# A change to a kernel

A Trainium2 kernel in raw Bass. Each change is traced through the code before it is run; then its result is given, and at the end why.

## The inputs

The reference program's inputs, by name, type and shape:

~~~text
L0_attn_x: float32 [4, 512, 256]
L0_attn_norm1_w: float32 [256]
L0_attn_wq: float32 [256, 128]
L0_attn_wk: float32 [256, 128]
L0_attn_wv: float32 [256, 256]
L0_attn_w_ig: float32 [256, 8]
L0_attn_b_ig: float32 [8]
L0_attn_w_fg: float32 [256, 8]
L0_attn_b_fg: float32 [8]
L0_attn_w_og: float32 [256, 256]
L0_attn_mh_w: float32 [256]
L0_attn_w_out: float32 [256, 256]
L0_attn_norm2_w: float32 [256]
L0_attn_w_gate: float32 [256, 1024]
L0_attn_w_up: float32 [256, 1024]
L0_attn_w_down: float32 [1024, 256]
L0_ffn_Wg: float32 [704, 256]
L0_ffn_Wu: float32 [704, 256]
L0_ffn_Wd: float32 [256, 704]
L0_ffn_Wr: float32 [8, 256]
L0_ffn_Ag: float32 [8, 16, 256]
L0_ffn_Bg: float32 [8, 704, 16]
L0_ffn_Au: float32 [8, 16, 256]
L0_ffn_Bu: float32 [8, 704, 16]
L0_ffn_Ad: float32 [8, 16, 704]
L0_ffn_Bd: float32 [8, 256, 16]
L1_attn_weight_qkv: float32 [768, 256]
L1_attn_weight_out: float32 [256, 256]
L1_ffn_w_gate: float32 [256, 1024]
L1_ffn_w_up: float32 [256, 1024]
L1_ffn_w_down: float32 [1024, 256]
~~~

## The kernel

This version passes the check below. Parts that the changes do not touch are left out, as marked.

~~~python
import concourse.bass as bass
from concourse import mybir
from contextlib import ExitStack
fp32 = mybir.dt.float32
fp32r = mybir.dt.float32r
ALU = mybir.AluOpType
ACT = mybir.ActivationFunctionType
AX = mybir.AxisListType
P = 128
B, S, D = 4, 512, 256
C = S // P
KD = D // P
# ... lines 13 to 23 left out
NF = FF // P
# ... lines 25 to 156 left out
def mlstm_phase(nc, g, src, after, following):
# ... lines 158 to 221 left out
    TANH, U, HALF, LN, G_COPIED = range(1, 6)
# ... lines 223 to 782 left out
    def _(dve):
# ... lines 784 to 892 left out
        def gate_rows():
            i, f = slice(0, R), slice(R, 2 * R)
            dve.wait_ge(act_rows, U)
# ... lines 896 to 996 left out
class Hidden:
    def __init__(self, nc, g, name, units, ring, rows, m, gate_up):
# ... lines 999 to 1006 left out
        self.down = g.counted(name + "_down", units, ring)
# ... lines 1008 to 1024 left out
    def act_hi(self, act, i, u):
        act.wait_ge(self.hidden.sem, self.hidden.at(i, u + 1))
        self.nc.scalar.activation(self.unit(i, u)[0], self.product(i, u), ACT.Copy).then_inc(self.hi.sem, 1)
    def dve_hidden(self, dve, i, u, up):
        r = slice(0, self.rows(u))
        dve.wait_ge(self.silu.sem, self.silu.at(i, u + 1))
        dve.wait_ge(self.down.sem, self.down.at(i, u + 1 - self.slots))
        self.nc.vector.tensor_tensor(out=self.product(i, u), in0=self.s[u % 2][r, :], in1=up[r, :], op=ALU.mult).then_inc(self.hidden.sem, 1)
    def dve_lo(self, dve, i, u):
        hi, lo = self.unit(i, u)
        dve.wait_ge(self.hi.sem, self.hi.at(i, u + 1))
        self.nc.vector.tensor_tensor(out=lo, in0=self.product(i, u), in1=f32(hi), op=ALU.subtract).then_inc(self.lo.sem, 1)
class Opening:
    def __init__(self, nc, g, fetch):
# ... lines 1039 to 1067 left out
        piece("down", g.ffn_w, at[5], FFN_DOWN)
# ... lines 1069 to 1087 left out
                last = product(self.nc, self.g.bank[2 * u + n], cut(self.pgu, slice(None), u, k, n), cut(self.yT, slice(None), k), k == 0, k == KD - 1)
        last.then_inc(self.gate_up.sem, 1)
    def turn_y(self, pe):
        pe.wait_ge(self.y_ready.sem, self.y_ready.at(0, C))
        for k in range(KD):
            for c in range(C):
                last = self.nc.tensor.transpose(self.bank(k)[:, c * P:(c + 1) * P], self.ys[:, c, k * P:(k + 1) * P], self.g.ident[:, :])
            last.then_inc(self.yT_t.sem, 1)
    def squares(self, act):
        for c in range(C):
            if c:
                act.wait_ge(self.squared.sem, self.squared.at(0, c))
            self.nc.scalar.activation(self.junk[:, :], self.g.xnf[:, c * D:(c + 1) * D], ACT.Square, accum_out=self.g.y_sq[:, c:c + 1]).then_inc(self.squared.sem, 1)
    def high_y(self, act):
        for k in range(KD):
            act.wait_ge(self.yT_t.sem, self.yT_t.at(0, k + 1))
            self.nc.scalar.activation(self.yT[0][:, k, :], self.bank(k)[:, :], ACT.Copy, scale=self.g.norm2_col[:, k:k + 1]).then_inc(self.yT_hi.sem, 1)
    def root(self, pool):
        pool.wait_ge(self.ms_ready.sem, self.ms_ready.at(0, 1))
        self.nc.gpsimd.tensor_tensor(out=self.g.y_rs[:, :], in0=self.g.y_ms[:, :], in1=self.g.minus_half[:, 0:C], op=ALU.pow).then_inc(self.powed.sem, 1)
    def mean_square(self, dve):
        dve.wait_ge(self.squared.sem, self.squared.at(0, C))
        self.nc.vector.tensor_scalar(out=self.g.y_ms[:, :], in0=self.g.y_sq[:, :], scalar1=1.0 / D, scalar2=1e-6, op0=ALU.mult, op1=ALU.add).then_inc(self.ms_ready.sem, 1)
    def scale_y(self, act):
        act.wait_ge(self.powed.sem, self.powed.at(0, 1))
        for c in range(C):
            self.nc.scalar.activation(self.ys[:, c, :], self.g.xnf[:, c * D:(c + 1) * D], ACT.Copy, scale=self.g.y_rs[:, c:c + 1]).then_inc(self.y_ready.sem, 1)
    def low_y(self, dve):
        for k in range(KD):
            dve.wait_ge(self.yT_hi.sem, self.yT_hi.at(0, k + 1))
            self.nc.vector.scalar_tensor_tensor(out=self.yT[1][:, k, :], in0=self.bank(k)[:, :], scalar=self.g.norm2_col[:, k:k + 1],
                                                in1=f32(self.yT[0][:, k, :]), op0=ALU.mult, op1=ALU.subtract).then_inc(self.yT_lo.sem, 1)
def fused_phase(nc, g, opening, l1):
    bank, ident = g.bank, g.ident
    a = slice(None)
    part = lambda pair, at, n: (pair[0][:, at:at + n], pair[1][:, at:at + n])
    shaped = lambda pair, how, **sizes: (pair[0].rearrange(how, **sizes), pair[1].rearrange(how, **sizes))
    pgu = opening.pgu
    pwd = shaped(part(g.mlp_w, MLP_GATE_UP, MLP_DOWN), "p (u d) -> p u d", u=NF)
    at = opening.at
    wr = g.ffn_w[0][:, 0:FFN_ROUTER].rearrange("p (k e) -> p k e", k=KD)[:, :, 0:2 * E]
    wa = shaped(part(g.ffn_w, at[1], FFN_RANKS), "p (k n r) -> p k n r", k=KD, n=2)
    width = lambda b: min(P, F - b * P)
    wgu = [shaped(part(g.ffn_w, at[2] + b * KD * 2 * P, KD * 2 * width(b)), "p (k n f) -> p k n f", k=KD, n=2) for b in range(FB)]
    FULL = F - FT
    ups_at = at[3] + FULL + 2 * FT + FT
    wb = [[part(g.ffn_w, at[3] + b * P, P) for b in range(FB - 1)] + [part(g.ffn_w, at[3] + FULL, FT)],
          [part(g.ffn_w, ups_at + b * P, P) for b in range(FB - 1)] + [part(g.ffn_w, at[3] + FULL + FT, 2 * FT)]]
    both_of_last = part(g.ffn_w, at[2] + (FB - 1) * KD * 2 * P, KD * 2 * FT)
    both_of_last = shaped(both_of_last, "p (k f) -> p k f", k=KD)
    wad = shaped(part(g.ffn_w, at[4], FFN_SQUEEZE), "p (b r) -> p b r", b=FB)
    wd = shaped(part(g.ffn_w, at[5], FFN_DOWN), "p (b d) -> p b d", b=FB)
    wbd = part(g.ffn_w, at[6], FFN_BACK)
    splitting, known = opening.splitting, opening.known
    SPLIT = {0: ("mlp3",), 1: ("router", "ranks", "mlp4"), 2: ("mlp5",), 3: ("mlp_down4",), 4: ("mlp6",), 5: ("mlp7",), 6: ("base0",), 7: ("expand",), 8: ("down",), 9: ("squeeze",), 11: ("base2",), 12: ("back",)}
    SPLIT_NEXT = {15: (0, 2), 17: (2, 3), 19: (3, 4), 20: (4, 5), 21: (5, 6), 23: (6, 7)}
    def splits(u):
        return [(known[name] - 1, known[name]) for name in SPLIT.get(u, ())]
    yT = opening.yT
    m = Map(nc, g.FREE + 2 * 4 * KD * S)
    spread_at = m.at
    selx = m("f_selx", [P, 4, C * E * RK])
    bf16 = mybir.dt.bfloat16
    ident16 = g.ident16[:, :].bitcast(bf16)
    exact = [selx[:, n, 0:C * E * RK // 2].bitcast(bf16) for n in range(2)]
    over = Map(nc, spread_at)
    xs, ys = over("f_xs", [P, C, D]), over("f_ys", [P, C, D])
    lg = Map(nc, spread_at + 4 * C * D)("f_lg", [2 * E, S])
    op0 = [m.pair("f_op0", [P, S])]
    z = Map(nc, m.at).pair("f_z", [P, S])
    op0.append(m.pair("f_op1", [P, S]))
    xT = m.pair("f_xT", [P, KD, S])
    low = [m.pair(f"f_a{n}", [P, S]) for n in range(2)]
    mask = m("f_mask", [P, 2, S])
    small = [m(f"f_small{n}", [P, C * E]) for n in range(7)]
    tiny = [m(f"f_tiny{n}", [P, C]) for n in range(7)]
    sel = m("f_sel", [P, 4, C * E])
    junk = m("f_junk", [P, D])
    sq, ms, rs = g.y_sq, g.y_ms, g.y_rs
    minus_mean = m("f_minus_mean", [P, C])
# ... lines 1168 to 1174 stand in the diff
    squared, ms_ready, powed, y_ready = opening.squared, opening.ms_ready, opening.powed, opening.y_ready
    yT_t, yT_hi, yT_lo = opening.yT_t, opening.yT_hi, opening.yT_lo
    xs_ready, xT_t, xT_hi, xT_lo = (sg("f_" + n, 2) for n in ("xs", "xTt", "xThi", "xTlo"))
    lg_ready, lg_copied, lgT, centred, exped = (sg("f_" + n, 1) for n in ("lg", "lgc", "lgT", "cent", "exp"))
    a_done, a_hi, a_lo = sg("f_a", 2), sg("f_ahi", 2), sg("f_alo", 2)
    spread, mask_t, mask_in, ops = sg("f_spread", 4), sg("f_maskt", 4), sg("f_maskin", 2), [sg("f_ops1", 4), sg("f_ops2", 4)]
    zprod, zsum, zhi, zlo, experts_done = sg("f_zprod", 2), sg("f_zsum", 1), sg("f_zhi", 1), sg("f_zlo", 1), sg("f_experts", 1)
    both, acc_free, late_ready, late_done = sg("f_both", 1), sg("f_accfree", 2), sg("f_late", 1), sg("f_late_done", 2)
    NPRE, NLATE = 18, 11
    pre_sem, late_steps = g.sems("f_pre"), sg("f_late_steps", NLATE)
    side = lambda i, u: (i + u + (u >= TURN)) % 2
    packed = lambda u: rows(u) < P
    gate = lambda i, u: bank[2 * side(i, u)]
    up = lambda i, u: gate(i, u)[P // 2:P, :] if packed(u) else bank[2 * side(i, u) + 1]
    y_bank = lambda i, k: bank[2 * side(i - 1, TURN + 1) + k]
    turn_bank = low_bank = [bank[4], bank[5]]
    acc = [bank[6], bank[7]]
    assert side(B - 1, U - 2) == 0 and side(0, 0) == 0
    chunk = lambda c: slice(c * P, (c + 1) * P)
    tile_of = lambda i, c, n=1: slice((i * C + c) * D, (i * C + c + n) * D)
    tiles = lambda i: slice(i * C, (i + 1) * C)
    block = g.block
    @block.sync
    def _(sp):
        sp.wait_ge(hid.down.sem, hid.down.at(B - 1, NF))
        for n in range(len(l1.fetch.groups)):
            l1.fetch.issue(sp, n)
    @block.tensor
    def _(pe):
        pe.sem_inc(hid.down.sem, hid.down.credit)
        def known_weights(i, name):
            if i == 0:
                pe.wait_ge(splitting.low, known[name])
        def turn_y(i):
            pe.wait_ge(y_ready.sem, y_ready.at(i, C))
            pe.wait_ge(hid.hidden.sem, hid.hidden.at(i - 1, TURN - 1))
            for k in range(KD):
                for c in range(C):
                    last = nc.tensor.transpose(y_bank(i, k)[:, chunk(c)], ys[:, c, k * P:(k + 1) * P], ident[:, :])
                last.then_inc(yT_t.sem, 1)
        def turn_x(i):
            pe.wait_ge(xs_ready.sem, xs_ready.at(i, 2))
            if i:
                pe.wait_ge(zprod.sem, zprod.at(i - 1, 2))
            for k in range(KD):
                for c in range(C):
                    last = nc.tensor.transpose(turn_bank[k][:, chunk(c)], xs[:, c, k * P:(k + 1) * P], ident[:, :])
                last.then_inc(xT_t.sem, 1)
        def gates(i, u):
            b, t = order[u]
            w = P if b == "mlp" else width(b)
            pe.wait_ge(hid.hidden.sem, hid.hidden.at(i, u if u == TURN else u - 1))
            if u == TURN + 1 and i < B - 1:
                pe.wait_ge(yT_lo.sem, yT_lo.at(i + 1, KD))
            if b == "mlp":
                if t == 0:
                    pe.wait_ge(yT_lo.sem, yT_lo.at(i, KD))
                known_weights(i, f"mlp{t}")
            elif t == 0:
                known_weights(i, "base0" if b < 2 else "base2")
            elif b == 0:
                pe.wait_ge(ops[t - 1].sem, ops[t - 1].at(i, 4))
                known_weights(i, "expand")
            if packed(u):
                o = gate(i, u)
                if t == 0:
                    for k in range(KD):
                        last = product(nc, o[:, :], cut(both_of_last, a, k), cut(xT, a, k), k == 0, k == KD - 1)
                else:
                    for n in range(2):
                        last = product(nc, o[0:P if n else FT, :], wb[n][b], cut(op0[n] if t == 1 else low[n], a, a), False, True)
                last.then_inc(hid.gate_up.sem, 1)
                return
            for n, o in ((0, gate(i, u)), (1, up(i, u))):
                if t and b != "mlp":
                    last = product(nc, o[0:w, :], wb[n][b], cut(op0[n] if t == 1 else low[n], a, a), False, True)
                else:
                    for k in range(KD):
                        weights, x = (cut(pgu, a, t, k, n), yT) if b == "mlp" else (cut(wgu[b], a, k, n), xT)
                        last = product(nc, o[0:w, :], weights, cut(x, a, k), k == 0, k == KD - 1)
            last.then_inc(hid.gate_up.sem, 1)
        def down(i, u):
            b, t = order[u]
            h = hid.unit(i, u)
            pe.wait_ge(hid.lo.sem, hid.lo.at(i, u + 1))
            if b == "mlp" or t == 0:
                if u == 0 and i:
                    pe.wait_ge(acc_free.sem, acc_free.at(i - 1, 2))
                if b == "mlp":
                    known_weights(i, "mlp_down" if t < NF // 2 else "mlp_down4")
                    w = cut(pwd, a, t)
                else:
                    known_weights(i, "down")
                    w = cut(wd, a, b)
                for c in range(C):
                    o = acc[c // 2][:, c % 2 * D:(c % 2 + 1) * D]
                    if packed(u):
                        nc.tensor.matmul(o, hid.whole(i, u)[:, chunk(c)], w[0], start=False, stop=False, skip_group_check=True)
                        last = nc.tensor.matmul(o, hid.whole(i, u)[:, chunk(c)], w[1], start=False, stop=False, skip_group_check=True)
                    else:
                        last = product(nc, o, cut(h, a, chunk(c)), w, u == 0 and c % 2 == 0, False)
            else:
                if b == 0:
                    pe.wait_ge(mask_in.sem, mask_in.at(i, t))
                    known_weights(i, "squeeze")
                if packed(u):
                    nc.tensor.matmul(low_bank[t - 1][:, :], wad[0][:, b], hid.whole(i, u)[:, :], start=False, stop=False, skip_group_check=True)
                    last = nc.tensor.matmul(low_bank[t - 1][:, :], wad[1][:, b], hid.whole(i, u)[:, :], start=False, stop=True, skip_group_check=True)
                else:
                    last = product(nc, low_bank[t - 1][:, :], cut(wad, a, b), h, b == 0, False)
            last.then_inc(hid.down.sem, 1)
        def router_and_ranks(i):
            pe.wait_ge(xT_lo.sem, xT_lo.at(i, KD))
            known_weights(i, "ranks")
            for k in range(KD):
                for part in range(2):
                    last = nc.tensor.matmul(turn_bank[0][0:2 * E, :], wr[:, k], xT[part][:, k], start=k == 0 and part == 0, stop=k == KD - 1 and part == 1,
                                            skip_group_check=True)
            last.then_inc(lg_ready.sem, 1)
            ranks(i, 0)
        def ranks(i, n):
            if n:
                pe.wait_ge(a_lo.sem, a_lo.at(i, n))
            for k in range(KD):
                last = product(nc, turn_bank[1][:, :], cut(wa, a, k, n), cut(xT, a, k), k == 0, k == KD - 1)
            last.then_inc(a_done.sem, 1)
        def turn_router(i):
            pe.wait_ge(lg_copied.sem, lg_copied.at(i, 1))
            for c in range(C):
                last = nc.tensor.transpose(turn_bank[0][:, 2 * c * E:2 * (c + 1) * E], lg[:, chunk(c)], ident[0:2 * E, 0:2 * E])
            last.then_inc(lgT.sem, 1)
        def turn_mask(i, n):
            pe.wait_ge(spread.sem, spread.at(i, n + 1))
            if n == 1:
                pe.wait_ge(a_lo.sem, a_lo.at(i, 2))
            elif n >= 2:
                pe.wait_ge(ops[n - 2].sem, ops[n - 2].at(i, 4))
            for c in range(C):
                if n < 2:
                    last = nc.tensor.matmul(turn_bank[n][:, chunk(c)], exact[n][:, c * ER:(c + 1) * ER], ident16, start=True, stop=True)
                else:
                    last = nc.tensor.transpose(turn_bank[n % 2][:, chunk(c)], selx[:, n, c * ER:(c + 1) * ER], ident[:, :])
            last.then_inc(mask_t.sem, 1)
        def experts_back(i):
            pe.wait_ge(zlo.sem, zlo.at(i, 1))
            known_weights(i, "back")
            for c in range(C):
                last = product(nc, acc[c // 2][:, c % 2 * D:(c % 2 + 1) * D], cut(z, a, chunk(c)), cut(wbd, a, a), False, False)
            last.then_inc(experts_done.sem, 1)
        for i in range(B):
            for u in range(U):
                if i or u > 1:
                    gates(i, u)
                if u < 2 and i:
                    down(i - 1, U - 2 + u)
                elif u in (4, 5) and i:
                    down(i, 2 * u - 8)
                    down(i, 2 * u - 7)
                elif u >= (6 if i else 2):
                    down(i, u - 2)
                if u == 2:
                    turn_x(i)
                elif u == 3:
                    if i:
                        experts_back(i - 1)
                    router_and_ranks(i)
                elif u == 4:
                    turn_router(i)
                elif u == 5:
                    ranks(i, 1)
                elif u == 7:
                    turn_mask(i, 0)
                    turn_mask(i, 1)
                elif u == 9:
                    turn_mask(i, 2)
                elif u == 10:
# ... lines 1351 to 1359 stand in the diff
        def split(i, u):
            if i == 0:
                for first, end in splits(u):
                    splitting.split_high(act, first, end)
        def square(i, c):
            nc.scalar.activation(junk[:, :], g.xnf[:, tile_of(i, c)], ACT.Square, accum_out=sq[:, c:c + 1]).then_inc(squared.sem, 1)
        def squares(i, chunks):
            for c in chunks:
                act.wait_ge(squared.sem, squared.at(i, c))
                if c == 0:
                    act.wait_ge(ms_ready.sem, ms_ready.at(i - 1, 1))
                square(i, c)
        def high_y(i):
            for k in range(KD):
                act.wait_ge(yT_t.sem, yT_t.at(i, k + 1))
                nc.scalar.activation(yT[0][:, k, :], y_bank(i, k)[:, :], ACT.Copy, scale=g.norm2_col[:, k:k + 1]).then_inc(yT_hi.sem, 1)
        def high_x(i):
            for k in range(KD):
                act.wait_ge(xT_t.sem, xT_t.at(i, k + 1))
                nc.scalar.activation(xT[0][:, k, :], turn_bank[k][:, :], ACT.Copy).then_inc(xT_hi.sem, 1)
        def copy_router(i):
            act.wait_ge(lg_ready.sem, lg_ready.at(i, 1))
            nc.scalar.activation(lg[:, :], turn_bank[0][0:2 * E, :], ACT.Copy).then_inc(lg_copied.sem, 1)
        def high_ranks(i, n):
            act.wait_ge(a_done.sem, a_done.at(i, n + 1))
            nc.scalar.activation(low[n][0][:, :], turn_bank[1][:, :], ACT.Copy).then_inc(a_hi.sem, 1)
        def exponentials(i):
            act.wait_ge(centred.sem, centred.at(i, 1))
            nc.scalar.activation(small[1][:, :], small[0][:, :], ACT.Exp).then_inc(exped.sem, 1)
        def copy_mask(i, n):
            act.wait_ge(mask_t.sem, mask_t.at(i, n + 3))
            nc.scalar.activation(mask[:, n, :], turn_bank[n][:, :], ACT.Copy).then_inc(mask_in.sem, 1)
        def high_z(i):
            act.wait_ge(zsum.sem, zsum.at(i, 1))
# ... lines 1394 to 1405 stand in the diff
                        high_z(i - 1)
                    high_x(i)
                elif u == 3:
                    copy_router(i)
                    high_ranks(i, 0)
                elif u == 5:
                    high_ranks(i, 1)
                elif u == 6:
                    exponentials(i)
                elif u in (9, 10):
                    copy_mask(i, u - 9)
                elif u == TURN - 1 and i < B - 1:
                    high_y(i + 1)
                if u in (7, 8) and i < B - 1:
                    squares(i + 1, (2 * u - 14, 2 * u - 13))
                split(i, u)
                if i == B - 1:
                    l1.split_high(act, *SPLIT_NEXT.get(u, (0, 0)))
                    if u == U - 4:
                        act.wait_ge(late_done.sem, late_done.at(B - 2, 2))
                    if u in (U - 4, U - 3, U - 2):
                        l1.first.norm(act, u - U + 4)
        hid.act_hi(act, B - 1, U - 1)
        l1.first.high(act)
    @block.gpsimd
    def _(pool):
        def root(i):
            pool.wait_ge(ms_ready.sem, ms_ready.at(i, 1))
            nc.gpsimd.tensor_tensor(out=rs[:, :], in0=ms[:, :], in1=g.minus_half[:, 0:C], op=ALU.pow).then_inc(powed.sem, 1)
        def sum_x(i):
            pool.wait_ge(xs_ready.sem, xs_ready.at(i, 2))
            at = g.res[:, tile_of(i, 0, C)]
            nc.gpsimd.tensor_tensor(out=at, in0=at, in1=g.xnf[:, tile_of(i, 0, C)], op=ALU.add).then_inc(both.sem, 1)
        def late(i):
            pool.wait_ge(late_ready.sem, late_ready.at(i, 1))
            nc.gpsimd.tensor_tensor(out=g.late_rstd[:, tiles(i)], in0=vv[:, :], in1=g.minus_half[:, 0:C], op=ALU.pow).then_inc(late_done.sem, 1)
            pool.wait_ge(late_done.sem, late_done.at(i, 1))
            nc.gpsimd.tensor_tensor(out=g.late_shift[:, tiles(i)], in0=minus_mean[:, :], in1=g.late_rstd[:, tiles(i)], op=ALU.mult).then_inc(late_done.sem, 1)
        for i in range(B):
            if i:
                late(i - 1)
            sum_x(i)
            if i < B - 1:
                root(i + 1)
    @block.vector
    def _(dve):
        dve.sem_inc(hid.hidden.sem, hid.hidden.credit)
        per_token = lambda t: t[:, :].rearrange("p (c e) -> p c e", e=E)
        lg_parts = turn_bank[0][:, 0:2 * C * E].rearrange("p (c t e) -> p c e t", t=2, e=E)
        lgv = per_token(small[4])
        def split(i, u):
            if i == 0:
                for first, end in splits(u):
                    splitting.split_low(dve, first, end)
        def mean_square(i):
            dve.wait_ge(squared.sem, squared.at(i, C))
            nc.vector.tensor_scalar(out=ms[:, :], in0=sq[:, :], scalar1=1.0 / D, scalar2=1e-6, op0=ALU.mult, op1=ALU.add).then_inc(ms_ready.sem, 1)
        def scale_y(i):
            dve.wait_ge(powed.sem, powed.at(i, 1))
            dve.wait_ge(mask_t.sem, mask_t.at(i - 1, 4))
            for c in range(C):
                nc.vector.tensor_scalar(out=ys[:, c, :], in0=g.xnf[:, tile_of(i, c)], scalar1=rs[:, c:c + 1],
                                        scalar2=None, op0=ALU.mult).then_inc(y_ready.sem, 1)
        def norm_x(i, half):
            if i:
                dve.wait_ge(mask_t.sem, mask_t.at(i - 1, 4))
            for c in (2 * half, 2 * half + 1):
                last = nc.vector.tensor_scalar(out=xs[:, c, :], in0=g.res[:, tile_of(i, c)], scalar1=g.mean[:, i * C + c:i * C + c + 1],
                                               scalar2=g.roots[:, i, 0, c:c + 1], op0=ALU.subtract, op1=ALU.mult)
            last.then_inc(xs_ready.sem, 1)
        def low_y(i):
            for k in range(KD):
                dve.wait_ge(yT_hi.sem, yT_hi.at(i, k + 1))
                nc.vector.scalar_tensor_tensor(out=yT[1][:, k, :], in0=y_bank(i, k)[:, :], scalar=g.norm2_col[:, k:k + 1],
                                               in1=f32(yT[0][:, k, :]), op0=ALU.mult, op1=ALU.subtract).then_inc(yT_lo.sem, 1)
        def low_x(i):
            for k in range(KD):
                dve.wait_ge(xT_hi.sem, xT_hi.at(i, k + 1))
                nc.vector.tensor_tensor(out=xT[1][:, k, :], in0=turn_bank[k][:, :], in1=f32(xT[0][:, k, :]), op=ALU.subtract).then_inc(xT_lo.sem, 1)
        def low_ranks(i, n):
# ... lines 1486 to 1489 left out
            dve.wait_ge(w.sem, w.done())
            nc.vector.tensor_tensor(out=per_token(one_hot), in0=per_token(found), in1=expand(tiny[n][:, :], E), op=ALU.is_equal).then_inc(w.sem, w.one())
            dve.wait_ge(w.sem, w.done())
        def spread_out(n):
            wide = exact[n] if n < 2 else selx[:, n, :]
            nc.vector.tensor_copy(wide.rearrange("p (x r) -> p x r", r=RK), expand(sel[:, n, :], RK)).then_inc(spread.sem, 1)
        def first_expert(i, w):
            dve.wait_ge(lgT.sem, lgT.at(i, 1))
            nc.vector.tensor_reduce(out=lgv, in_=lg_parts, op=ALU.add, axis=AX.X).then_inc(w.sem, w.one())
            dve.wait_ge(w.sem, w.done())
            nc.vector.tensor_reduce(out=tiny[0][:, :], in_=lgv, op=ALU.max, axis=AX.X).then_inc(w.sem, w.one())
            dve.wait_ge(w.sem, w.done())
            nc.vector.tensor_tensor(out=per_token(small[0]), in0=lgv, in1=expand(tiny[0][:, :], E), op=ALU.subtract).then_inc(centred.sem, 1)
            dve.wait_ge(centred.sem, centred.at(i, 1))
            nc.vector.scalar_tensor_tensor(out=small[3][:, :], in0=small[0][:, :], scalar=0.0, in1=g.expert_rank[:, :], op0=ALU.is_equal, op1=ALU.mult).then_inc(w.sem, w.one())
            dve.wait_ge(w.sem, w.done())
            ranked_first(small[3], small[5], 3, w)
            nc.vector.scalar_tensor_tensor(out=small[2][:, :], in0=small[5][:, :], scalar=-3e38, in1=small[0][:, :], op0=ALU.mult, op1=ALU.add).then_inc(w.sem, w.one())
            nc.vector.tensor_scalar(out=sel[:, 0, :], in0=small[5][:, :], scalar1=2.0, scalar2=None, op0=ALU.mult).then_inc(w.sem, w.one())
            dve.wait_ge(w.sem, w.done())
            spread_out(0)
        def second_expert(i, w):
            nc.vector.tensor_reduce(out=tiny[4][:, :], in_=per_token(small[2]), op=ALU.max, axis=AX.X).then_inc(w.sem, w.one())
            dve.wait_ge(w.sem, w.done())
            nc.vector.tensor_tensor(out=per_token(small[3]), in0=per_token(small[2]), in1=expand(tiny[4][:, :], E), op=ALU.is_equal).then_inc(w.sem, w.one())
            dve.wait_ge(w.sem, w.done())
            nc.vector.tensor_tensor(out=small[4][:, :], in0=small[3][:, :], in1=g.expert_rank[:, :], op=ALU.mult).then_inc(w.sem, w.one())
            dve.wait_ge(w.sem, w.done())
            ranked_first(small[4], small[6], 5, w)
            nc.vector.scalar_tensor_tensor(out=sel[:, 1, :], in0=small[6][:, :], scalar=2.0, in1=sel[:, 0, :], op0=ALU.mult, op1=ALU.subtract).then_inc(w.sem, w.one())
            dve.wait_ge(w.sem, w.done())
            spread_out(1)
        def weigh(i, w):
            dve.wait_ge(exped.sem, exped.at(i, 1))
            nc.vector.tensor_reduce(out=tiny[1][:, :], in_=per_token(small[1]), op=ALU.add, axis=AX.X).then_inc(w.sem, w.one())
            dve.wait_ge(w.sem, w.done())
            nc.vector.reciprocal(out=tiny[2][:, :], in_=tiny[1][:, :]).then_inc(w.sem, w.one())
            dve.wait_ge(w.sem, w.done())
            nc.vector.tensor_tensor(out=per_token(small[2]), in0=per_token(small[1]), in1=expand(tiny[2][:, :], E), op=ALU.mult).then_inc(w.sem, w.one())
            dve.wait_ge(w.sem, w.done())
            nc.vector.tensor_tensor(out=sel[:, 2, :], in0=sel[:, 0, :], in1=small[2][:, :], op=ALU.mult).then_inc(w.sem, w.one())
            nc.vector.scalar_tensor_tensor(out=sel[:, 3, :], in0=small[6][:, :], scalar=2.0, in1=small[2][:, :], op0=ALU.mult, op1=ALU.mult).then_inc(w.sem, w.one())
            dve.wait_ge(w.sem, w.done())
            for n in (2, 3):
                spread_out(n)
        def operands(i, t):
            dve.wait_ge(mask_t.sem, mask_t.at(i, t + 1))
            for n in range(2):
                for part in range(2):
                    out = (op0 if t == 0 else low)[n][part]
                    nc.vector.tensor_tensor(out=out[:, :], in0=f32(low[n][part][:, :]), in1=turn_bank[t][:, :], op=ALU.mult).then_inc(ops[t].sem, 1)
        def weigh_experts(i):
            dve.wait_ge(hid.down.sem, hid.down.at(i, U))
            for t in range(2):
                nc.vector.tensor_tensor(out=mask[:, t, :], in0=low_bank[t][:, :], in1=mask[:, t, :], op=ALU.mult).then_inc(zprod.sem, 1)
            dve.wait_ge(zprod.sem, zprod.at(i, 2))
            nc.vector.tensor_tensor(out=mask[:, 0, :], in0=mask[:, 0, :], in1=mask[:, 1, :], op=ALU.add).then_inc(zsum.sem, 1)
        def low_z(i):
            dve.wait_ge(zhi.sem, zhi.at(i, 1))
            nc.vector.tensor_tensor(out=z[1][:, :], in0=mask[:, 0, :], in1=f32(z[0][:, :]), op=ALU.subtract).then_inc(zlo.sem, 1)
        def add(i):
            dve.wait_ge(both.sem, both.at(i, 1))
            dve.wait_ge(experts_done.sem, experts_done.at(i, 1))
            dve.wait_ge(hid.down.sem, hid.down.at(i, U))
            for n in range(2):
                at = g.res[:, tile_of(i, 2 * n, 2)]
                nc.vector.tensor_tensor(out=at, in0=acc[n][:, :], in1=at, op=ALU.add).then_inc(acc_free.sem, 1)
        def late_statistics(i):
            w = Steps(late_steps.sem, i, NLATE)
            for c in range(C):
                dve.wait_ge(acc_free.sem, acc_free.at(i, c // 2 + 1))
                nc.vector.bn_stats(out=st[:, c, :], in_=g.res[:, tile_of(i, c)]).then_inc(w.sem, w.one())
            dve.wait_ge(w.sem, w.done())
            if i:
                dve.wait_ge(late_done.sem, late_done.at(i - 1, 2))
            moments(nc, w, st, mean[:, :], var[:, :], tiny)
            nc.vector.tensor_scalar(out=minus_mean[:, :], in0=mean[:, :], scalar1=-1.0, scalar2=None, op0=ALU.mult).then_inc(w.sem, w.one())
            nc.vector.tensor_scalar(out=vv[:, :], in0=var[:, :], scalar1=1e-5, scalar2=None, op0=ALU.add).then_inc(late_ready.sem, 1)
            w.close("late statistics")
        nc.vector.tensor_copy(ident16, ident[:, :])
# ... lines 1570 to 1583 stand in the diff
                elif u == 2:
                    if i:
                        low_z(i - 1)
                    low_x(i)
                elif u == 3 and i:
                    add(i - 1)
                elif u == 4:
                    low_ranks(i, 0)
                    if i:
                        late_statistics(i - 1)
                elif u == 5:
                    first_expert(i, w)
                elif u == 6:
                    second_expert(i, w)
                    low_ranks(i, 1)
                elif u == 7:
                    weigh(i, w)
                    w.close("experts")
                elif u == 8:
                    operands(i, 0)
                elif u == 9:
                    operands(i, 1)
                elif u == TURN - 1 and i < B - 1:
                    low_y(i + 1)
                if i < B - 1:
                    if u == 10:
                        mean_square(i + 1)
                    elif u == 14:
                        scale_y(i + 1)
                    elif u in (15, 16):
                        norm_x(i + 1, u - 15)
                split(i, u)
                if i == B - 1:
                    l1.split_low(dve, *SPLIT_NEXT.get(u, (0, 0)))
        hid.dve_lo(dve, B - 1, U - 1)
        l1.first.low(dve)
    rest = Shared()
    rest.zprod, rest.zsum, rest.zhi, rest.zlo, rest.back, rest.back_added = zprod, zsum, zhi, zlo, experts_done, acc_free
    rest.mask_t, rest.both, rest.hid = mask_t, both, hid
    rest.stats, rest.late_done, rest.stat_steps = late_ready, late_done, late_steps
    rest.mask, rest.z, rest.wbd, rest.low_bank, rest.acc = mask, z, wbd, low_bank, acc
    return rest
def layer1_weights(nc, g, src):
    lo = Map(nc, g.W0)("l_lo", [P, L1_ALL], fp32r)
    raw = Map(nc, g.W0)("l_raw", [P, L1_ALL])
    at = Map(nc, g.W0 + 4 * L1_ALL)
    wqv, wo, wd = at("l_wqv", [P, KD, 3 * D], fp32r), at("l_wo", [P, KD, D], fp32r), at("l_wd", [P, 2, 4, D], fp32r)
    assert at.at <= g.W0 + 8 * MLP_ALL
    behind, ahead = Map(nc, at.at), Map(nc, g.F_HI)
    wgu = [[place(f"l_wgu{k}{n}", [P, 4, FF // 4], fp32r) for n in range(2)] for k, place in ((0, behind), (1, ahead))]
    assert KD == 2 and behind.at - at.at <= 4 * (FFN_ROUTER + FFN_RANKS + 3 * KD * 2 * P)
    a, b, c = L1_QKV, L1_QKV + L1_GATE_UP, L1_QKV + L1_GATE_UP + L1_OUT
    views = Shared()
    views.wqv = wqv, lo[:, 0:a].rearrange("p (k n) -> p k n", k=KD)
    views.wgu = wgu, lo[:, a:b].rearrange("p (k n j q) -> p k n j q", k=KD, n=2, j=4)
    views.wo = wo, lo[:, b:c].rearrange("p (k n) -> p k n", k=KD)
    views.wd = wd, lo[:, c:].rearrange("p (c j d) -> p c j d", c=2, j=4)
    fetch = Fetch(g.sems, "l", [[(raw[:, x:y], src[:, x:y])] for x, y in ((0, a), (a, b), (b, L1_ALL))])
    raw_qv, raw_gu = raw[:, 0:a].rearrange("p (k n) -> p k n", k=KD), raw[:, a:b].rearrange("p (k n j q) -> p k n j q", k=KD, n=2, j=4)
    raw_o, raw_d = raw[:, b:c].rearrange("p (k n) -> p k n", k=KD), raw[:, c:].rearrange("p (c j d) -> p c j d", c=2, j=4)
    pieces = [Piece(wqv[:, k, :], views.wqv[1][:, k, :], raw_qv[:, k, :], 0) for k in range(KD)]
    pieces += [Piece(wgu[k][n][:, :, :], views.wgu[1][:, k, n], raw_gu[:, k, n], 1) for k in range(KD) for n in range(2)]
    pieces += [Piece(wo[:, :, :], views.wo[1], raw_o, 2)]
    pieces += [Piece(wd[:, n], views.wd[1][:, n], raw_d[:, n], 2) for n in range(2)]
    made = Weights(nc, g.sems, "l_w", fetch, pieces)
    made.views = views
    made.spots = Shared()
    made.spots.a, made.spots.c, made.spots.d = Map(nc, behind.at), Map(nc, ahead.at), Map(nc, g.FREE)
    made.first = FirstTile(nc, g)
    return made
class FirstTile:
    def __init__(self, nc, g):
        self.nc, self.g, self.early = nc, g, B - 1
        old = Map(nc, g.XN)
        self.xs, self.xT, self.spare = old("l_xs", [P, B, D]), old.pair("l_xT0", [P, KD, S]), old
        sg = g.counted
        self.x_ready, self.xT_t, self.xT_hi, self.xT_lo = sg("l_x", 1, 1), sg("l_xTt", KD, KD), sg("l_xThi", KD, KD), sg("l_xTlo", KD, KD)
        self.banks = [g.bank[0], g.bank[1]]
        self.cols = slice(0, self.early * P)
    def norm(self, act, l):
# ... lines 1664 to 1683 left out
def layer1_phase(nc, g, splitting, rest, out):
# ... lines 1685 to 1688 left out
    GP = 4
# ... lines 1690 to 1727 left out
    hi, lo, down = sg("l_hi", NF), sg("l_lo", NF), sg("l_down", NF, GP)
# ... lines 1729 to 1750 left out
    def _(pe):
        pe.sem_inc(down.sem, down.credit)
        def downs(i, c):
            for j in range(GP):
# ... lines 1755 to 1759 left out
                last.then_inc(down.sem, 1)
        def last_downs(i, c):
            for n in range(2):
# ... lines 1763 to 1767 left out
                last.then_inc(down.sem, GP // 2)
# ... lines 1769 to 1889 left out
    def _(act):
# ... lines 1891 to 1899 left out
        def act_hi(i, u):
            act.wait_ge(kept.sem, kept.at(i, u + 1))
            act.wait_ge(down.sem, down.at(i, u + 1 - GP))
            nc.scalar.activation(ring[u % GP][0][:, :], h[u // GP][u % GP][:, :], ACT.Copy).then_inc(hi.sem, 1)
# ... lines 1904 to 1950 left out
        def body(i, following):
# ... lines 1952 to 1961 left out
            if following is not None:
# ... lines 1963 to 1965 left out
                for j in range(GP):
                    act_hi(i, j)
# ... lines 1968 to 1971 left out
                act_hi(i, GP)
                act_hi(i, GP + 1)
                act_silu(following, 1)
                act_hi(i, GP + 2)
                act_hi(i, GP + 3)
                opening(following)
            else:
                act_abs(i, GP + 2)
                act_hi(i, 0)
                act_silu(i, GP + 3)
                act_hi(i, 1)
                act_abs(i, GP + 3)
                act_hi(i, 2)
                act_hi(i, 3)
                high_o(i)
                for j in range(GP):
                    act_hi(i, GP + j)
# ... lines 1989 to 2064 left out
    def _(dve):
# ... lines 2066 to 2075 left out
        def weigh_experts(n):
            x = token_cols(n)
            for t in range(2):
                dve.wait_ge(rest.hid.down.sem, rest.hid.down.at(B - 1, rest.hid.units - (0 if t else 2)))
# ... lines 2080 to 2168 left out
        def add(i):
            for n in range(2):
                dve.wait_ge(down.sem, down.at(i, NF - GP // 2 if i == C - 1 and n == 0 else NF))
# ... lines 2172 to 2309 left out
~~~

## The check

Each version is built for the chip and then run in the instruction-level simulator with its race detector on. The run must end, and the outputs must be finite and agree with the reference within bounds. A version can fail by a data race, a semaphore race, a deadlock, NaN or inf, wrong values, a read of memory that it has not written, or a refusal by the build. The simulator fills memory that was never written with NaN and refuses most reads of bytes that still belong to an earlier tile.

## Change 1, to the kernel above

~~~diff
--- before.py
+++ after.py
@@ -1168,7 +1168,7 @@
     st, mean, var, vv = m("f_st", [P, C, 6]), m("f_mean", [P, C]), m("f_var", [P, C]), m("f_vv", [P, C])
     order = [("mlp", u) for u in range(NF)] + [(b0 + n, t) for b0 in range(0, FB, 2) for t in range(3) for n in range(2)]
     U = len(order)
-    TURN = U - 6
+    TURN, LAST = U - 6, (B - 1, U - 1)
     rows = lambda u: P if order[u][0] == "mlp" else width(order[u][0])
     hid = Hidden(nc, g, "h", U, 4, rows, m, opening.gate_up)
     sg = g.counted
@@ -1351,9 +1351,9 @@
                     turn_mask(i, 3)
                 elif u == TURN - 1 and i < B - 1:
                     turn_y(i + 1)
-        down(B - 1, U - 2)
         pe.wait_ge(hid.hidden.sem, hid.hidden.at(B - 1, U - 1))
         l1.first.turn(pe)
+        down(B - 1, U - 2)
         down(B - 1, U - 1)
     @block.scalar
     def _(act):
@@ -1394,12 +1394,14 @@
             nc.scalar.activation(z[0][:, :], mask[:, 0, :], ACT.Copy).then_inc(zhi.sem, 1)
         for i in range(B):
             for u in range(U):
+                if (i, u) == LAST:
+                    hid.act_hi(act, i, u - 1)
                 hid.act_silu(act, i, u, gate(i, u))
                 if i == 0 and u == 0:
                     splitting.split_high(act, opening.OPEN, known["mlp_down"])
-                if u:
+                if u and (i, u) != LAST:
                     hid.act_hi(act, i, u - 1)
-                elif i:
+                elif u == 0 and i:
                     hid.act_hi(act, i - 1, U - 1)
                 if u == 2:
                     if i:
@@ -1570,14 +1572,16 @@
         for i in range(B):
             w = Steps(pre_sem, i, NPRE)
             for u in range(U):
+                if (i, u) == LAST:
+                    hid.dve_lo(dve, i, u - 1)
                 hid.dve_hidden(dve, i, u, up(i, u))
                 if i == 0 and u == 0:
                     splitting.split_low(dve, opening.OPEN, known["mlp_down"])
                     norm_x(0, 0)
                     norm_x(0, 1)
-                if u:
+                if u and (i, u) != LAST:
                     hid.dve_lo(dve, i, u - 1)
-                elif i:
+                elif u == 0 and i:
                     hid.dve_lo(dve, i - 1, U - 1)
                 if u == 1 and i:
                     weigh_experts(i - 1)
~~~

### Trace

1. The diff, hunk by hunk.
 - Names: `LAST = (B - 1, U - 1)` is added. `TURN` is unchanged.
 - PE tail: `down(B - 1, U - 2)` moves behind `pe.wait_ge(hid.hidden.sem, ...)` and `l1.first.turn(pe)`. It touches the hid ring, `wad`, `low_bank`, banks 0 and 1, and the sems `lo`, `hidden`, `down`, `xT_t`.
 - ACT loop: for the last pair only, `act_hi(U-2)` moves ahead of `act_silu(U-1)`. `elif i` becomes `elif u == 0 and i`.
 - DVE loop: for the last pair only, `dve_lo(U-2)` moves ahead of `dve_hidden(U-1)`, with the same `elif` change.

2. Sizes. B = 4. `act_hi(i, GP + 3)` in layer 1 gives NF = 8. `order` has NF + 3*FB entries (FB even), and its last block is (FB-2,0),(FB-1,0),(FB-2,1),(FB-1,1),(FB-2,2),(FB-1,2). The FB line is left out. `SPLIT_NEXT` reaches key 23, which fits FB = 6 and U = 26, used below as an example. The code's assertion `side(B - 1, U - 2) == 0` holds for it: (3+24+1)%2 = 0. Unit 24 therefore uses banks 0 and 1. Unit 25 is packed, has side 1, and uses bank 2.

3. Is any call lost or doubled by the new conditions?
 - i=0,u=0: `(0,0) == LAST` is false, `u and ...` is false, and `u == 0 and i` is false, so nothing is issued, as before.
 - i=1,u=0: `act_hi(0,25)` is issued.
 - i=1,u=12: `act_hi(1,11)`.
 - i=3,u=24: `act_hi(3,23)`.
 - i=3,u=25: the new head issues `act_hi(3,24)`, then the silu. The `if` is false, and `u == 0` guards the `elif`, so no stray `act_hi(2,25)` appears.
 - After the loop, `act_hi(3,25)` is issued.

 The DVE follows the same pattern. Each unit has one hi and one lo, in increasing order, so the counts keep their meaning.

4. Does the ACT move make a cycle? `act_hi(3,24)` waits `hidden.at(i, 25)`. That is met by `dve_hidden(3,24)`, which the DVE issues in trip 24, before anything new. It needs silu(24), issued by ACT in trip 24, and `down.at(i, 21)`, meaning units 0 to 20. PE issued `down(3,20)` in trip 22. silu(25) then waits only behind hidden(24). Its input comes from `gates(3,25)`, which waits `hidden.at(i, 24)`. No link needs silu(25) before hidden(24). Closed.

5. Does the DVE move make a cycle? `dve_lo(3,24)` waits `hi.at(i, 25)`, which ACT now issues before silu(25). This pairing matters: had ACT kept the old order, the lo would merely have waited for silu(25). `dve_hidden(3,25)` then waits silu 26 and `down.at(i, 22)`, units 0 to 21. `down(3,21)` is issued in PE trip 23, and `down(3,23)` in trip 25 needs `lo.at(i, 24)`, which the DVE issued in trip 24. None of these waits needs `down(3,24)`, the call that moved.

6. Buffers around those moves. There are four ring slots: unit 24 has slot 0 and unit 25 slot 1. The body of `unit` is left out, but `Hidden(..., U, 4, ...)` and `u + 1 - self.slots` agree on four.
 - Could hidden(25) overwrite a product still wanted? The old order wrote product 25 before lo(24) read product 24, so those two could already coexist. The new order reads 24 first.
 - Product 23 was read by hi(23), and lo(23) waited for that hi on the DVE in trip 24.
 - silu(25) writes `s[1]`, last read by hidden(23). `gates(3,25)` waited for hidden count 24, and silu(25) needs those gates through `gate_up`.
 - lo(24) and hi(24) read data made by hidden(24). Hi waits `hidden.at(i, 25)` and lo waits on the hi count, so the DVE's own read-after-write is covered by a semaphore chain, as the Trainium skill's Vector page demands.

7. PE tail: may the transposes write banks 0 and 1 before `down(3,24)`? `self.banks = [g.bank[0], g.bank[1]]`. Their last content is gates(24), read by silu(24) on ACT and by hidden(24) on DVE through `up`. `pe.wait_ge(hid.hidden.sem, hid.hidden.at(B - 1, U - 1))` is count 25, so hidden(24) has completed, and it needed silu(24) complete. hi(24) and lo(24) read the SBUF product, not PSUM. silu(25) and hidden(25) may now run beside the transposes, but they read bank 2, or side 1 in general. No bank is shared.

8. Accumulation bits. Transposes into banks 0 and 1 clear flags only there. The PSUM page of the Trainium skill ties the clearing to the bank and quadrants written. The open groups are in banks 5 to 7. `down(3,24)` is (4,2) and goes to `low_bank[1]`, bank 5, with `b == 0` false, so it continues the sum from (0,2). The transposes do not touch that bank. `down(3,25)` still follows it. Closed.

9. Can `turn` wait for something behind `down(3,24)`? Its body is left out, as is that of `norm`. The `norm` calls stand in ACT trips 22, 23 and 24. In the old code all three preceded `act_hi(3,24)` on ACT, and `down(3,24)` needed that hi. The norms therefore cannot have needed `down(3,24)`. `first.high` and `first.low` come after hi(25) and lo(25) on their queues and wait for transposes now issued sooner. ACT reaches `high` after hi(25), which needs hidden(25), free of the moved down by step 5. No cycle appears in the printed lines.

10. What did `xT_t` formerly imply? MATMULs complete in program order, so it used to imply that `down(3,24)` was done, and it no longer does.
 - `first.high` and `first.low` presumably fill the `xT` pair, placed by `Map(nc, g.XN)`. The moved down reads the ring, placed by `m` above `g.FREE`, and `wad` in `ffn_w`.
 - The l1 weights ahead of it are bounded by `behind.at - at.at <= 4 * (FFN_ROUTER + FFN_RANKS + 3 * KD * 2 * P)`, short of `at[4]`, where `wad` lies.
 - Layer 1 PE work other than `l1.first.turn` still comes after both downs.
 - `Map(nc, g.FREE)` and the other spots are first written in left-out lines. A write there that leaned on `xT_t` alone would be exposed, but no printed line shows one.

11. The turn's loss of an indirect order. Formerly `down(3,24)` waited lo(24), behind hidden(25) on the DVE, so the turn came after hidden(25). Only banks 2 and 3 would need that, and the turn uses 0 and 1. Its xs input has its own `x_ready`, whose wait is in left-out lines.

12. Later waits on `down`. Layer 1 `weigh_experts` waits `units - 2` = 24 for t = 0. Unit 23 is (5,1), the last writer of `low_bank[0]`, so the count is right. For t = 1 it waits 26, which includes both (4,2) and (5,2). PE still increments in order 24, 25. `sp` waits only for NF in the last tile. No wait changes its producer.

13. Weighing. The riskiest new access is the transposes into banks 0 and 1 ahead of `down(3,24)`. It is closed by the wait for hidden count U-1 together with `side(B - 1, U - 2) == 0`. The ACT and DVE moves are matched, conserve every increment and form no cycle. The remaining doubt is a layer 1 write in left-out lines that relied on the older, stronger meaning of `xT_t`. The forecast is a pass.

Verdict before the run: it passes the check (chance of passing: 89 in 100).

### Result

The version passed the check.

## Why change 1 passed

A near version failed with a data race:

~~~text
RaceCondition: Single-core race (core 0)
WRITE(h_ring1_hi_2191) without proper synchronization with prior op READ(h_ring1_hi_2191) which is PE instruction #2636, but this WRITE is only synchronized with PE instructions through #2634.
Prior Instruction I-4460 :  PE Matmult out=[dt.float32@bank_set+2048:[[4096, 128], [1, 512]]] in=[dt.float32r@h_ring1_hi_2191_set:[[512, 128], [1, 512]], dt.float32r@fused_lo_64_set+11648:[[13568, 128], [1, 128]]] start_tensor_calc=False stop_tensor_calc=True tile_size=(128, 128) tile_position=(0, 0)  update:S[h_down]++1
[cut]
~~~

From that version to this one:

~~~diff
--- before.py
+++ after.py
@@ -1402,5 +1402,5 @@
                 if u and (i, u) != LAST:
                     hid.act_hi(act, i, u - 1)
-                elif i:
+                elif u == 0 and i:
                     hid.act_hi(act, i - 1, U - 1)
                 if u == 2:
@@ -1582,5 +1582,5 @@
                 if u and (i, u) != LAST:
                     hid.dve_lo(dve, i, u - 1)
-                elif i:
+                elif u == 0 and i:
                     hid.dve_lo(dve, i - 1, U - 1)
                 if u == 1 and i:
~~~

The version holds because every unit still gets exactly one hi and one lo. The place most easily broken is the last trip, where `if u and (i, u) != LAST` becomes false although `u` is not 0. Both branches then depend on `elif u == 0 and i`, on ACT and on DVE.

With `elif i:` the last trip fell through to `hid.act_hi(act, i - 1, U - 1)` and the matching `dve_lo`. That hi is tile 2's last unit over again. Its waits were met a tile earlier, so nothing holds it back from a slot refilled since.

The message names the victim: a PE read of `h_ring1_hi_2191` with `stop_tensor_calc=True`, output at element 2048 of `bank_set` (bank 4, `low_bank[0]`), updating `h_down`. That fits the second packed matmul of `down(3, U - 3)`. The write was ordered only through PE #2634, likely the end of `gates(3, U - 1)`, which the silu before it waits for; the down's read is #2636. The message as shown names the written tensor but not the writing instruction. ACT's stray hi is the likely writer; the DVE's stray lo, which the near version also issued, has the same gap, and neither was run alone.

The rule comes from the code: a slot may be refilled only after the down that reads it, and of the printed `act_hi`, `dve_hidden` and `dve_lo` only `dve_hidden` waits for `down`; a hi or lo is covered through the hidden of its own unit. The moved hi, lo and PE down keep their waits.

On a chip. No chip run of this version is shown, and a pass in the simulator leaves that open.

The trace in hindsight. The forecast was right. Step 3 decided it: "no stray `act_hi(2,25)` appears" names exactly the call that the near version issued.

Step 6 is false in "unit 24 has slot 0 and unit 25 slot 1". The message puts `down(3, U - 3)` and the stray hi of tile 2's last unit both in ring1. Within-tile numbering cannot do that, since their indices differ by two; a running count can: with U = 26, 101 and 77 both leave 1 modulo 4. Units 24 and 25 are then in slots 2 and 3. The step's argument survives.

U = 26, and steps 9 to 11 on `turn`, `norm` and the layer 1 writes, rested on left-out lines. The pass settles the doubt about `xT_t` for the simulator only.

To carry over. When a guard excludes one trip from an `if`, run that trip through the `elif` too: a branch that used to mean `u == 0` may now issue an old unit's write into a ring slot still being read.
